# Group-normalised gated projection with residual, then normalised deformable three-by-three convolution

A Trainium2 kernel in raw Bass, and a series of changes to it. Each change is traced through the code, then its result is given.

The first phase walks 64 groups of four channels: the sync engine loads each group, the vector, scalar, tensor and GpSimd engines normalise, project and gate it, and the result goes to `x1_pad` in DRAM. The second phase walks 64 bands of four image rows, in windows of six columns whose source area is 10 by 12 pixels, one pixel per partition (`WPIX` = 120). For each band the offsets are convolved, a matmul with `select` (copied from `chosen`) gives the distance of every tap's sample to every source row and column, and `make_hats` turns the distances into interpolation hats. The scalar engine's queue stores the hats to `hat_rows`, `spread_hats` broadcasts them into `hy_all` and `hx_all`, and `weigh` multiplies them into `weights` for the sampling matmuls. Explicit semaphores order all engines and DMAs, and a flag-guarded path handles offsets that reach too far.

## The inputs

The reference program's inputs, by name, type and shape:

~~~text
x: float32 [2, 128, 128, 128]
L0_conv_Wa: float32 [128, 128]
L0_conv_ba: float32 [128]
L0_conv_Wb: float32 [128, 128]
L0_conv_bb: float32 [128]
L0_conv_Wg: float32 [128, 128]
L0_conv_bg: float32 [128]
L0_conv_Wo: float32 [128, 128]
L0_conv_bo: float32 [128]
L1_conv_w_off: float32 [18, 128, 3, 3]
L1_conv_b_off: float32 [18]
L1_conv_w_def: float32 [128, 128, 3, 3]
~~~

## The kernel

This version passes the check below. Parts that the changes do not touch are left out, as marked.

~~~python
from contextlib import ExitStack
import concourse.bass as bass
from concourse import mybir
IMGS, CH, HH, WW = 2, 128, 128, 128
P = 128
GC = 4
GROUPS = IMGS * CH // GC
GPI = CH // GC
FG = GC * WW
TAPS, NOFF = 9, 18
REACH = 2
MARGIN = REACH + 1
BR, WC = 4, 6
BPI = HH // BR
BANDS = IMGS * BPI
WINDOWS = -(-WW // WC)
LASTC = WW - (WINDOWS - 1) * WC
SRC_R, SRC_C = BR + 2 * MARGIN, WC + 2 * MARGIN
WPIX = SRC_R * SRC_C
PADR = HH + 2 * MARGIN
PADC = (WINDOWS - 1) * WC + SRC_C
BW = BR * WW
PAIRS = WINDOWS // 2
TGROUPS = -(-WINDOWS // 4)
BELOW_ALL = -1e30
EPS = 1e-5
TINY = 1e-30
ALU = mybir.AluOpType
ACT = mybir.ActivationFunctionType
AX = mybir.AxisListType
F32 = mybir.dt.float32
BF16 = mybir.dt.bfloat16
F16 = mybir.dt.float16
I32 = mybir.dt.int32
PART0, PART1, PART2, CONE = 0, 32, 64, 96
CROWS = 4
Y_ROWS, X_ROWS = SRC_R * TAPS, SRC_C * TAPS
RAW_AT = 96
CONST_AT = RAW_AT + NOFF
SUM_ROWS = CONST_AT + 3
TROWS = 3
CHUNK = TROWS * BW
IN_OFF = 16 * 3
IN_SELECT, SELECT_STEPS = 16 * 9, 8
BAND_STEPS, ROW_STEPS = 12, 2 + 4 * TAPS
ABG_STEPS = 11
W_STEPS = 16
FINAL_STEPS = 14
KROWS = CONE + CROWS
AXIS_ROWS = 32
OWN = 3 * TAPS
PIXEL_SCALE, WEIGHT_TOP = 128.0, 8192.0
DEF, OFF = 0, 1
def wait(eng, sem, n):
    if isinstance(n, int) and n <= 0:
        return
    eng.wait_ge(sem, n)
# ... lines 58 to 66 left out
def preact_conv_kernel(nc, x, Wa, ba, Wb, bb, Wg, bg, Wo, bo, w_off, b_off, w_def,
                       ident_d, group_mask_d, select_d, select_all_d, coords_d, out):
    with ExitStack() as ctx:
        def sb(name, shape, dt=F32):
            return ctx.enter_context(nc.sbuf_tensor(name, shape, dt))
        def sem(name):
            return ctx.enter_context(nc.semaphore(name))
        x1_pad = nc.dram_tensor("x1_pad", [IMGS, CH, PADR, PADC], F32, kind="Internal").ap()
        hat_rows = [nc.dram_tensor("hat_y", [2, TROWS, SRC_R, CHUNK], F32, kind="Internal").ap(),
                    nc.dram_tensor("hat_x", [2, TROWS, SRC_C, CHUNK], F32, kind="Internal").ap()]
        pairs = [ctx.enter_context(nc.psum_tensor(f"pair{i}", [P, 2, 512], F32)) for i in range(2)]
        bank = [pairs[0][:, 0], pairs[0][:, 1], pairs[1][:, 0], pairs[1][:, 1]]
        bank += [ctx.enter_context(nc.psum_tensor(f"bank{i}", [P, 512], F32))[:]
                 for i in range(4, 8)]
        XR, BATCH = 8, 4
# ... lines 82 to 109 left out
        XA = 6
# ... lines 111 to 117 left out
        dev, dev2, vare, rstd, nbias = (sb(n, [P, BR2, BATCH])
                                        for n in ("dev", "dev2", "vare", "rstd", "nbias"))
        z = sb("z", [P, 2, PADC, SRC_R])
        xT, aT, gT, bm, gated = (z[:].rearrange("p s w r -> p (s w r)")[:, i * FG:(i + 1) * FG]
                                 for i in range(5))
        x_bo = sb("x_bo", [P, 2, FG])
        hy_all, hx_all = (sb(n, [P, TAPS, BW]) for n in ("hy_all", "hx_all"))
        hy_flat, hx_flat = (t[:].rearrange("p k c -> p (k c)") for t in (hy_all, hx_all))
        x1g = (hy_flat[:, 0:BATCH * GC * PADC]
               .rearrange("p (s f w) -> p s f w", s=BATCH, f=GC))
        pad_rows = hx_flat[:, 0:MARGIN * PADC]
        s6 = sb("s6", [P, BATCH, 6])
        mv1 = sb("mv1", [P, BR2, BATCH, 2])
        mv2 = sb("mv2", [P, GROUPS, 2])
        mg2 = sb("mg2", [P, GROUPS, 2])
        devs = sb("devs", [P, GROUPS])
        devs2 = sb("devs2", [P, GROUPS])
        vare2 = sb("vare2", [P, GROUPS])
        picked = sb("picked", [P, 2, IMGS, GPI])
        stats_c = sb("stats_c", [P, 2, IMGS])
        norm_c = sb("norm_c", [P, 2, IMGS])
        norm_band = sb("norm_band", [P, 2, IMGS, BPI])
        raw = sb("raw", [P, 2, SRC_R * PADC])
        z_hi, z_lo = (sb(n, [P, WW + 2, BR + 2], F16) for n in ("z_hi", "z_lo"))
        offs4 = sb("offs4", [P, BW])
        farthest = sb("farthest", [P, BANDS])
        dist = sb("dist", [P, 2, BW])
        hats = sb("hats", [P, 2, BW])
        w_work = [weights[:, 0].rearrange("p k c -> p (k c)")[:, 0:TAPS * P],
                  weights[:, 0].rearrange("p k c -> p (k c)")[:, TAPS * P:TAPS * (P + NOFF)]]
        w_flat = [w_defs[:].rearrange("p k c -> p (k c)"),
                  w_offs[:].rearrange("p k c -> p (k c)")]
        w_split = [w_work[0].rearrange("p (k c) -> p k c", k=TAPS),
                   w_work[1].rearrange("p (k c) -> p k c", k=TAPS)]
        w_his, w_los = ([both[0][:], both[1][:, :, 0:NOFF]]
                        for both in ((w_hi, woff_hi), (w_lo, woff_lo)))
        zT = sb("zT", [WPIX, 2, WINDOWS, P])
        samples_hi, samples_lo = (sb(n, [P, 2, TAPS, BW], F16)
                                  for n in ("samples_hi", "samples_lo"))
        res = x_bo
        y = sb("y", [P, 2, BW])
        select_all = sb("select_all", [P, NOFF, P], BF16)
        far_band = sb("far_band", [BANDS, 1])
        far_any = sb("far_any", [1, 1])
        flags = sb("flags", [1, BANDS], I32)
        any_flag = sb("any_flag", [1, 1], I32)
        norm_now = sb("norm_now", [P, 2])
        band_row = sb("band_row", [P, 1])
        row_shift = sb("row_shift", [P, 1])
        middle = sb("middle", [NOFF, BW], BF16)
        parts = sb("parts", [P, BW], BF16)
        offs, rest = hy_all[0:NOFF, 0], hy_all[0:NOFF, 1]
        row_in, row_z, row_zT = (hy_all[:, 2, i * P:(i + 1) * P] for i in range(3))
        far_dist, far_hats, far_weights = hx_all[:, 0:2], hx_all[:, 2:4], weights[:, 1, 0]
        samples = weights[:, 0]
        in_f32 = sem("in_f32")
        in_off = sem("in_off")
        in_def = sem("in_def")
        const_set = sem("const_set")
        in_select = sem("in_select")
        select_set = sem("select_set")
        rows_spread = sem("rows_spread")
        rows_copied = sem("rows_copied")
        x_in = [sem(f"x_in{s}") for s in range(XR)]
        x1_out = [sem(f"x1_out{s}") for s in range(BATCH)]
        pad_set = sem("pad_set")
        pad_out = sem("pad_out")
        bn_done = sem("bn_done")
        mv_ready = sem("mv_ready")
# ... lines 187 to 207 left out
        gated_ready = sem("gated_ready")
        o_done = sem("o_done")
        xbo_ready = sem("xbo_ready")
        x1_ready = sem("x1_ready")
        bn2_done = sem("bn2_done")
        mv1_ready = sem("mv1_ready")
        mv2_ready = sem("mv2_ready")
        final = sem("final")
        raw_in = [sem(f"raw_in{s}") for s in range(2)]
        res_in = [sem(f"res_in{s}") for s in range(2)]
        z_ready = sem("z_ready")
        z_hi_ready = sem("z_hi_ready")
        z_lo_ready = sem("z_lo_ready")
        off_done = sem("off_done")
        off_evicted = sem("off_evicted")
        located = sem("located")
        dist_ready = sem("dist_ready")
        reached = sem("reached")
        hat_out = [sem(f"hat_out{s}") for s in range(2)]
        hat_in = [sem(f"hat_in{g}") for g in range(TROWS)]
        hats_ready = sem("hats_ready")
        weights_ready = sem("weights_ready")
        z_turned = sem("z_turned")
        zT_a = sem("zT_a")
        zT_v = sem("zT_v")
        sampled = sem("sampled")
        samples_ready = sem("samples_ready")
        lows_ready = sem("lows_ready")
        scaling = sem("scaling")
        conv_done = sem("conv_done")
        y_ready = sem("y_ready")
        y_out = [sem(f"y_out{s}") for s in range(2)]
        far_step = sem("far_step")
        flags_ready = sem("flags_ready")
        waits_taken = sem("waits_taken")
        band_row_set = sem("band_row_set")
        g_raw_in, g_row_in, g_res_in, g_y_out = (sem(f"g_{n}") for n in ("raw_in", "row_in",
                                                                         "res_in", "y_out"))
        g_off_done, g_row_turned, g_coord_done, g_sampled, g_conv_done = (
            sem(f"g_{n}") for n in ("off_done", "row_turned", "coord_done", "sampled", "conv_done"))
        g_step, g_z_ready, g_coords_ready, g_row_ready, g_zT_ready = (
            sem(f"g_{n}") for n in ("step", "z_ready", "coords_ready", "row_ready", "zT_ready"))
        g_weights_ready, g_added, g_y_ready = (
            sem(f"g_{n}") for n in ("weights_ready", "added", "y_ready"))
        def after_wait(eng):
            eng.sem_inc(waits_taken, 1)
        def general(eng, band, per_band, at_start=None, before_image=None, before_band=None):
            eng.wait_ge(flags_ready, 2)
            needed = eng.value_load(any_flag[:], min_val=0, max_val=1)
            with eng.If(needed != 0):
                if at_start:
                    at_start()
                with eng.Fori(0, IMGS) as img:
                    if before_image:
                        before_image()
# ... lines 263 to 275 left out
        def batch_ahead(g, s):
            if s % BATCH != 2:
                return None
            if isinstance(g, int):
                c = g // BATCH + 1
                return (c, c % BR2) if c < GROUPS // BATCH else None
            return ((g - s) // BATCH + s // BATCH + 1, (s // BATCH + 1) % BR2)
        B_T, B_A, B_B, B_G, B_AB, B_O, B_ST, B_W = range(8)
        B_OFF, B_CONV, B_ZT, B_S = 2, 3, (4, 5), (6, 7)
        def zT_copied(n, g):
            a = sum(1 for h in range(g + 1) if h % 2 == 0)
            v = g + 1 - a
            na = (TGROUPS + 1) // 2
            return n * na + a, n * (TGROUPS - na) + v
        def sampled_pair(b):
            return bank[B_S[b]][:, 0:TAPS * 2 * WC * BR].rearrange("p (k c) -> p k c", k=TAPS)
        ORDER = [(step[0], int(step[1:])) for step in (
            "k0 O0 s0 s1 Q0 k1 s2 T0 k2 s3 H0 T1 T2 k3 s4 T3 s5 T4 k4 T5 c0 s6 c1 z0 k5 s7 "
            "c2 c3 z1 k6 s8 c4 c5 k7 s9 c6 k8 s10 c7 c8").split()]
        def landed(n, u, step):
            return step * (n // 2 + 1) if isinstance(n, int) else (n - u) * (step // 2) + step
        def bands(eng, stages, prologue):
            prologue()
            def band(n, u):
                for kind, j in ORDER:
                    ahead = {"c": -1, "s": 0, "k": 1, "T": 1, "O": 2, "Q": 2, "H": 2, "z": 3}[kind]
                    if isinstance(n, int) and not 0 <= n + ahead < BANDS:
                        continue
                    if kind in stages:
                        stages[kind](n + ahead, (u + ahead) % 2, j)
            over(eng, 3, 4, BANDS + 1, 2, band)
        block = ctx.enter_context(nc.Block())
        @block.sync
        def _(sp):
            def load_x(g, s):
                wait(sp, x_turned, g - XR + 1)
                wait(sp, xbo_ready, g - XR + 1)
                sp.dma_start(xg[:, s, :].rearrange("p (f w) -> p f w", f=GC),
                             x_groups[bass.ds(g, 1)].rearrange("g h f w -> (g h) f w")
                             ).then_inc(x_in[s], 16)
            for g in range(BATCH):
                load_x(g, g)
            for dst, src in ((w_abg[:, 0], Wa), (w_abg[:, 1], Wb), (w_abg[:, 2], Wg), (w_o[:], Wo),
                             (bias_a[:], ba.rearrange("(p a) -> p a", a=1)),
                             (bias_g[:], bg.rearrange("(p a) -> p a", a=1)),
                             (row_b[:], bb.rearrange("(a p) -> a p", a=1)),
                             (row_o[:], bo.rearrange("(a p) -> a p", a=1)),
                             (ident[:], ident_d), (group_mask[:], group_mask_d)):
                sp.dma_start(dst, src).then_inc(in_f32, 16)
            for g in range(BATCH, XR):
                load_x(g, g)
            sp.dma_start(w_offs[:], w_off).then_inc(in_off, 16)
            sp.wait_ge(const_set, 7)
            sp.dma_start(bias_off[0:NOFF, :],
                         b_off.rearrange("(p a) -> p a", a=1)).then_inc(in_off, 16)
            sp.dma_start(parts[CONE:KROWS, :], coords_d).then_inc(in_off, 16)
            sp.dma_start(w_defs[:], w_def).then_inc(in_def, 16)
            sp.dma_start(select_all[:], select_all_d).then_inc(in_def, 16)
            sp.wait_ge(select_set, 2)
            sp.dma_start(ramps[CONST_AT:SUM_ROWS, :], coords_d[0:3]).then_inc(in_select, 16)
            for axis, size in enumerate((SRC_R, SRC_C)):
                used = size * TAPS
                sp.dma_start(chosen[CONST_AT + 1 + axis:CONST_AT + 2 + axis, axis, 0:used],
                             coords_d[0:1, 0:used]).then_inc(in_select, 16)
                for g in range(TROWS):
                    at = g * TROWS * size
                    sp.dma_start(
                        chosen[CONST_AT:CONST_AT + 1, axis, at:at + TROWS * size]
                        .rearrange("p (o k) -> p o k", k=TROWS),
                        select_d[axis * AXIS_ROWS + OWN:axis * AXIS_ROWS + OWN + 1,
                                 g * TROWS:(g + 1) * TROWS, :]
                        .rearrange("p k (c r) -> p c r k", r=SRC_R)
                        [:, 0:(1, SRC_C)[axis], 0:(SRC_R, 1)[axis], :]
                        .rearrange("p c r k -> p (c r) k"),
                        allow_slow_non_contiguous=True).then_inc(in_select, 16)
            sp.wait_ge(pad_set, 1)
            for b in range(IMGS):
                for r in (0, PADR - MARGIN):
                    sp.dma_start(x1_pad[b, :, r:r + MARGIN, :].rearrange("c r w -> c (r w)"),
                                 pad_rows).then_inc(pad_out, 16)
            def store_x1(g, s):
                wait(sp, x1_ready, g + 1)
                sp.dma_start(x1_groups[bass.ds(g, 1), MARGIN:MARGIN + HH]
                             .rearrange("g r f w -> (g r) f w"),
                             x1g[:, s % BATCH]).then_inc(x1_out[s % BATCH], 16)
            def group(g, s):
                if isinstance(g, int) and g == 5:
                    sp.wait_ge(select_set, SELECT_STEPS - 1)
                    sp.dma_start(chosen[RAW_AT:RAW_AT + NOFF], chosen[0:NOFF]
                                 ).then_inc(in_select, 16)
                if not isinstance(g, int) or g + XR < GROUPS:
                    load_x(g + XR, s)
                if not isinstance(g, int) or g > 0:
                    store_x1(g - 1, (s - 1) % XR)
            over(sp, XR, XR, GROUPS, XR, group)
            store_x1(GROUPS - 1, (GROUPS - 1) % XR)
            for s in range(BATCH):
                sp.wait_ge(x1_out[s], 16 * GROUPS // BATCH)
            sp.wait_ge(pad_out, 16 * 2 * IMGS)
            def load_raw(n, s):
                wait(sp, z_ready, n - 1)
                sp.dma_start(raw[:, s, :],
                             x1_pad[bass.ds(n // BPI, 1), :, bass.ds(n % BPI * BR, SRC_R), :]
                             .rearrange("b c r w -> (b c) (r w)")).then_inc(raw_in[s], 16)
            def load_res(n, s):
                wait(sp, y_ready, n - 1)
                sp.dma_start(res[:, s, :].rearrange("p (r w) -> p r w", r=BR),
                             x1_pad[bass.ds(n // BPI, 1), :, bass.ds(n % BPI * BR + MARGIN, BR),
                                    MARGIN:MARGIN + WW]
                             .rearrange("b c r w -> (b c) r w")).then_inc(res_in[s], 16)
            def store_y(n, s):
                wait(sp, y_ready, n + 1)
                sp.dma_start(out_v[bass.ds(n // BPI, 1), :, bass.ds(n % BPI * BW, BW)]
                             .rearrange("b c q -> (b c) q"), y[:, s, :]).then_inc(y_out[s], 16)
            def spread_hats(n, s):
                sp.wait_ge(hat_out[s], landed(n, s, 32))
                for g in range(TROWS):
                    wait(sp, weights_ready, TAPS * (n - 1) + TROWS * (g + 1))
                    rows = [hat_rows[0][s, g].rearrange("(o r) c -> o r c", o=1),
                            hat_rows[1][s, g].rearrange("(r o) c -> r o c", o=1)]
                    for dst, src in zip((hy_flat, hx_flat), rows):
                        sp.dma_start(dst[0:WPIX, g * CHUNK:(g + 1) * CHUNK],
                                     src.broadcast_to([SRC_C, SRC_R, CHUNK])
                                     ).then_inc(hat_in[g], 16)
            load_raw(0, 0)
            load_raw(1, 1)
            load_raw(2, 0)
            spread_hats(0, 0)
            load_raw(3, 1)
            spread_hats(1, 1)
            def band(n, s):
                known = isinstance(n, int)
                if not known or n + 4 < BANDS:
                    load_raw(n + 4, s)
                if not known or n >= 2:
                    store_y(n - 2, s)
                if not known or n < BANDS:
                    load_res(n, s)
                if not known or n + 2 < BANDS:
                    spread_hats(n + 2, s)
            over(sp, 2, 6, BANDS + 2, 2, band)
            for s in range(2):
                sp.wait_ge(y_out[s], 16 * BANDS // 2)
            def far_band_io(img, b, n):
                sp.dma_start(raw[:, 0, :], x1_pad[bass.ds(img, 1), :, bass.ds(b * BR, SRC_R), :]
                             .rearrange("b c r w -> (b c) (r w)")).then_inc(g_raw_in, 16)
                sp.dma_start(res[:, 0, :].rearrange("p (r w) -> p r w", r=BR),
# ... lines 423 to 430 left out
                sp.wait_ge(g_y_ready, n + 1)
                sp.dma_start(out_v[bass.ds(img, 1), :, bass.ds(b * BW, BW)]
                             .rearrange("b c q -> (b c) q"), y[:, 0, :]).then_inc(g_y_out, 16)
                sp.wait_ge(g_y_out, 16 * n + 16)
# ... lines 435 to 438 left out
        def _(pe):
            pe.wait_ge(const_set, 2)
            def spread_rows():
                pe.wait_ge(in_f32, 160)
                nc.tensor.matmul(bank[B_B][:, 0:P], ones_row[:], row_b[:], start=True, stop=True)
                nc.tensor.matmul(bank[B_B][:, P:2 * P], ones_row[:], row_o[:], start=True,
                                 stop=True).then_inc(rows_spread, 1)
            def mean_sum(c, s):
                wait(pe, mv_ready, BATCH * (c + 1))
                wait(pe, vare_ready, c)
                nc.tensor.matmul(bank[B_ST][:, 0:2 * BATCH], average[:],
                                 mv[:, s].rearrange("p g k -> p (g k)"), start=True,
                                 stop=True).then_inc(mean_summed, 1)
            def var_sum(c, s):
                wait(pe, dev2_ready, c + 1)
                nc.tensor.matmul(bank[B_ST][:, 2 * BATCH:3 * BATCH], average[:], dev2[:, s],
                                 start=True, stop=True).then_inc(var_summed, 1)
# ... lines 456 to 465 left out
            def gate(g):
                wait(pe, gated_ready, g + 1)
                wait(pe, x1_ready, g)
                for f in range(GC):
                    mm = nc.tensor.matmul(bank[B_O][:, f * P:(f + 1) * P],
                                          gated[:, f * P:(f + 1) * P], w_o[:],
                                          start=True, stop=True)
                mm.then_inc(o_done, 1)
# ... lines 474 to 537 left out
            gate(GROUPS - 1)
            pe.wait_ge(mv2_ready, GROUPS)
            nc.tensor.matmul(bank[B_ST][:, 0:2 * GROUPS], average[:],
                             mv2[:].rearrange("p g k -> p (g k)"), start=True,
# ... lines 542 to 555 left out
            def locate(n, u, _):
                pe.wait_ge(off_evicted, n + 1)
                wait(pe, dist_ready, n)
                for axis in range(2):
                    mm = nc.tensor.matmul(pairs[0][:, axis, :], select[:, axis, :],
                                          offs4[0:SUM_ROWS, :], start=True, stop=True)
                mm.then_inc(located, 1)
# ... lines 563 to 619 left out
            def offsets(n, u, _):
                wait(pe, z_lo_ready, n + 1)
                wait(pe, off_evicted, n)
                convolve_offset_parts().then_inc(off_done, 1)
            def prologue():
                pe.wait_ge(select_set, SELECT_STEPS)
                pe.wait_ge(scaling, W_STEPS)
                offsets(0, 0, 0)
                for g in range(TGROUPS):
                    turn_windows(0, 0, g)
                locate(0, 0, 0)
                offsets(1, 1, 0)
                locate(1, 1, 0)
# ... lines 633 to 672 left out
        def _(act):
# ... lines 674 to 685 left out
            def high_x(g):
                wait(act, xT_ready, g + 1)
                wait(act, g_done, g)
                nc.scalar.copy(xT_hi[:], xT[:]).then_inc(xT_hi_ready, 1)
# ... lines 690 to 725 left out
            def evict_offsets(n, u, _):
                act.wait_ge(off_done, n + 1)
                wait(act, located, n)
                nc.scalar.activation(offs4[0:CONST_AT, :], bank[B_OFF][0:CONST_AT, :], ACT.Identity,
                                     bias=bias_off[0:CONST_AT, :],
                                     scale=unscale[0:CONST_AT, OFF:OFF + 1]
                                     ).then_inc(off_evicted, 1)
            def distances(n, u, _):
                act.wait_ge(located, n + 1)
                wait(act, hats_ready, n)
                wait(act, reached, n)
                nc.scalar.activation(dist[:], pairs[0][:], ACT.Abs).then_inc(dist_ready, 1)
            def store_hats(n, u, _):
                wait(act, hats_ready, n + 1)
                for axis, rows in enumerate((Y_ROWS, X_ROWS)):
                    act.dma_start(hat_rows[axis][u].rearrange("g r (k c) -> (g r k) c", k=TROWS),
                                  hats[0:rows, axis, :]).then_inc(hat_out[u], 16)
            def copy_samples(n, u, p):
                b = (PAIRS * u + p) % 2
                wait(act, sampled, PAIRS * n + p + 1)
                if p == 0:
                    wait(act, conv_done, n - 1)
                c0, c1 = 2 * p * WC * BR, min(2 * (p + 1) * WC * BR, BW)
                nc.scalar.activation(samples_hi[:, u, :, c0:c1], sampled_pair(b)[:, :, 0:c1 - c0],
                                     ACT.Copy, scale=PIXEL_SCALE).then_inc(samples_ready, 1)
            def copy_windows(n, u, g):
# ... lines 752 to 757 left out
                nc.scalar.copy(zT[:, u, 4 * g:4 * g + c, :].rearrange("p w c -> p (w c)"),
                               bank[B_ZT[0]][0:WPIX, 0:c * P]).then_inc(zT_a, 1)
            def prologue():
                act.wait_ge(select_set, SELECT_STEPS)
                act.wait_ge(scaling, W_STEPS)
                act.wait_ge(final, FINAL_STEPS)
                for half in range(2):
                    make_z(0, 0, half)
                evict_offsets(0, 0, 0)
                for half in range(2):
                    make_z(1, 1, half)
                for g in range(TGROUPS):
                    copy_windows(0, 0, g)
                distances(0, 0, 0)
                evict_offsets(1, 1, 0)
                store_hats(0, 0, 0)
                distances(1, 1, 0)
                store_hats(1, 1, 0)
                for half in range(2):
                    make_z(2, 0, half)
# ... lines 778 to 780 left out
        def _(dve):
# ... lines 782 to 784 left out
            def row_stats(g, s):
                if isinstance(g, int):
                    dve.wait_ge(x_in[s], 16 * (g // XR + 1))
                else:
                    dve.wait_ge(x_in[s], (g - s) * (16 // XR) + 16)
                nc.vector.bn_stats(st6[:, s, :], xg[:, s, :]).then_inc(bn_done, 1)
            def row_means(g, s):
                nc.vector.bn_aggr(mv[:, s // BATCH, s % BATCH, :], st6[:, s, :]).then_inc(mv_ready, 1)
# ... lines 793 to 810 left out
            def norm_bias(c, s):
                dve.wait_ge(rstd_ready, c + 1)
                nc.vector.scalar_tensor_tensor(
                    out=nbias[:, s], in0=mg[:, s, :, 0], scalar=-1.0,
                    in1=rstd[:, s], op0=ALU.mult, op1=ALU.mult).then_inc(nb_ready, 1)
            def add_x(g, s):
# ... lines 817 to 819 left out
                if isinstance(g, int):
                    wait(dve, x1_out[r], 16 * (g // BATCH))
                else:
                    dve.wait_ge(x1_out[r], (g - r) * (16 // BATCH))
                h = x1g[:, r, :, MARGIN:MARGIN + WW]
                nc.vector.tensor_tensor(
# ... lines 826 to 830 left out
            def x1_means(g, s):
                nc.vector.bn_aggr(mv1[:, s // BATCH, s % BATCH, :],
                                  s6[:, s % BATCH, :]).then_inc(mv1_ready, 1)
            def keep_x1_means(g, s):
                dve.wait_ge(mv1_ready, g + 1)
                nc.vector.tensor_copy(
                    mv2[:, bass.ds(g - (BATCH - 1), BATCH), :].rearrange("p g k -> p (g k)"),
                    mv1[:, s // BATCH].rearrange("p g k -> p (g k)")).then_inc(mv2_ready, BATCH)
# ... lines 839 to 866 left out
            def scale_weights(g):
# ... lines 868 to 872 left out
                            out=w_work[j], in0=w_flat[j], scalar=-1.0, in1=w_flat[j],
                            op0=ALU.mult, op1=ALU.max).then_inc(scaling, 1)
                elif g == 3:
                    dve.wait_ge(scaling, 2)
                    for j in (DEF, OFF):
                        nc.vector.tensor_reduce(w_most[:, j:j + 1], w_work[j], AX.X,
                                                ALU.max).then_inc(scaling, 1)
                elif g == 4:
                    dve.wait_ge(select_set, 2)
                    for axis, size in enumerate((SRC_R, SRC_C)):
                        for t in range(TROWS):
                            at = t * TROWS * size
                            ins = nc.vector.tensor_copy(
                                chosen[0:RAW_AT, axis, at:at + TROWS * size]
                                .rearrange("p (o k) -> p o k", k=TROWS),
                                select_all[0:RAW_AT, 2 * t * TROWS:2 * (t + 1) * TROWS, 0:size]
                                .rearrange("p (k d) o -> p d o k", d=2)[:, axis])
                        ins.then_inc(select_set, 1)
                    for q in range(0, RAW_AT, 32):
                        nc.vector.tensor_copy(chosen[q:q + 32, 0, RAW_AT:RAW_AT + NOFF],
                                              ident[q:q + 32, q:q + NOFF]).then_inc(select_set, 1)
                elif g == 5:
                    dve.wait_ge(scaling, 5)
                    nc.vector.tensor_reduce(
                        w_top[:], bank[B_W][0:1, 0:2 * P].rearrange("p (j c) -> p j c", j=2),
                        AX.X, ALU.max).then_inc(scaling, 1)
                elif g == 6:
                    dve.wait_ge(in_select, IN_SELECT + 16)
                    nc.vector.tensor_copy(select[:], chosen[0:SUM_ROWS])
                    nc.vector.tensor_copy(offs4[RAW_AT:SUM_ROWS, :],
                                          ramps[RAW_AT:SUM_ROWS, :]).then_inc(select_set, 1)
                elif g == 7:
                    dve.wait_ge(scaling, 7)
                    nc.vector.tensor_scalar(w_top_all[:], bank[B_W][:, 0:2], TINY, None,
                                            ALU.max).then_inc(scaling, 1)
            for g in range(XA):
# ... lines 909 to 911 left out
                if g == BATCH - 1:
# ... lines 913 to 919 left out
                    nc.vector.memset(chosen[:], 0.0).then_inc(select_set, 1)
                    nc.vector.memset(ramps[:], 0.0).then_inc(select_set, 1)
                    nc.vector.memset(farthest[:], 0.0)
                    nc.vector.memset(minus_one[:], -1.0).then_inc(const_set, 1)
# ... lines 924 to 933 left out
            def group(g, s):
                known = isinstance(g, int)
                ahead = not known or g + XA < GROUPS
                t = (s + XA) % XR
                behind = not known or g > 0
# ... lines 939 to 974 left out
                if known:
                    scale_weights(g)
            over(dve, XR, XR, GROUPS, XR, group)
            last = (GROUPS - 1, (GROUPS - 1) % XR)
            add_x(*last)
            dve.wait_ge(bn2_done, GROUPS)
            x1_means(*last)
            keep_x1_means(*last)
            dve.wait_ge(final, 1)
            nc.vector.tensor_copy(mg2[:].rearrange("p g k -> p (g k)"),
                                  bank[B_ST][:, 0:2 * GROUPS]).then_inc(final, 1)
            dve.wait_ge(final, 2)
            nc.vector.tensor_tensor(devs[:], mv2[:, :, 0], mg2[:, :, 0],
# ... lines 988 to 991 left out
            nc.vector.scalar_tensor_tensor(
                out=vare2[:], in0=bank[B_ST][:, 2 * GROUPS:3 * GROUPS], scalar=EPS,
                in1=mg2[:, :, 1], op0=ALU.add, op1=ALU.add).then_inc(final, 1)
            dve.wait_ge(final, 6)
            for j, per_group in enumerate((vare2[:], mg2[:, :, 0])):
                nc.vector.tensor_tensor(
                    picked[:, j], per_group.rearrange("p (b g) -> p b g", b=IMGS),
                    group_mask[:].rearrange("p (b g) -> p b g", b=1)
                    .broadcast_to([P, IMGS, GPI]), ALU.mult).then_inc(final, 1)
            dve.wait_ge(final, 8)
            for j in range(2):
                nc.vector.tensor_reduce(stats_c[:, j, :], picked[:, j], AX.X,
                                        ALU.add).then_inc(final, 1)
            dve.wait_ge(final, 11)
            nc.vector.scalar_tensor_tensor(
                out=norm_c[:, 1, :], in0=stats_c[:, 1, :], scalar=-1.0, in1=norm_c[:, 0, :],
                op0=ALU.mult, op1=ALU.mult).then_inc(final, 1)
            dve.wait_ge(final, 12)
            for j in range(2):
                nc.vector.tensor_copy(
                    norm_band[:, j],
                    norm_c[:, j, :].rearrange("p (b n) -> p b n", n=1)
                    .broadcast_to([P, IMGS, BPI])).then_inc(final, 1)
            def make_hats(n, u, _):
                dve.wait_ge(dist_ready, n + 1)
                if not isinstance(n, int) or n > 0:
                    dve.wait_ge(hat_out[1 - u], landed(n - 1, 1 - u, 32))
                nc.vector.tensor_scalar(hats[:], dist[:], -1.0, 0.0, ALU.add,
                                        ALU.min).then_inc(hats_ready, 1)
                nc.vector.tensor_reduce(farthest[RAW_AT:CONST_AT, bass.ds(n, 1)],
                                        dist[RAW_AT:CONST_AT, 0, :], AX.X,
                                        ALU.max).then_inc(reached, 1)
            def copy_samples_lo(n, u, p):
                b = (PAIRS * u + p) % 2
                wait(dve, samples_ready, PAIRS * n + p + 1)
                if p == 0:
                    wait(dve, conv_done, n - 1)
                c0, c1 = 2 * p * WC * BR, min(2 * (p + 1) * WC * BR, BW)
                nc.vector.scalar_tensor_tensor(
                    out=samples_lo[:, u, :, c0:c1], in0=sampled_pair(b)[:, :, 0:c1 - c0],
                    scalar=PIXEL_SCALE, in1=samples_hi[:, u, :, c0:c1],
                    op0=ALU.mult, op1=ALU.subtract).then_inc(lows_ready, 1)
            def split_z(n, u, _):
                dve.wait_ge(z_hi_ready, n + 1)
                nc.vector.scalar_tensor_tensor(
                    out=z_lo[:], in0=z[:, u, MARGIN - 1:MARGIN + 1 + WW,
                                       MARGIN - 1:MARGIN + 1 + BR],
                    scalar=PIXEL_SCALE, in1=z_hi[:], op0=ALU.mult,
                    op1=ALU.subtract).then_inc(z_lo_ready, 1)
            def copy_windows(n, u, g):
# ... lines 1042 to 1047 left out
                nc.vector.tensor_copy(zT[:, u, 4 * g:4 * g + c, :].rearrange("p w c -> p (w c)"),
                                      bank[B_ZT[1]][0:WPIX, 0:c * P]).then_inc(zT_v, 1)
            def add_x1(n, u, k):
                if k < TAPS - 1:
# ... lines 1052 to 1064 left out
            def prologue():
                dve.wait_ge(scaling, W_STEPS)
                split_z(0, 0, 0)
                for g in range(TGROUPS):
                    copy_windows(0, 0, g)
                make_hats(0, 0, 0)
                split_z(1, 1, 0)
                make_hats(1, 1, 0)
                split_z(2, 0, 0)
            def split_next(n, u, half):
                if half == 1:
                    split_z(n, u, 0)
# ... lines 1077 to 1092 left out
            def free_row():
                dve.sem_inc(g_row_ready, 1)
            def first_row():
                nc.vector.memset(band_row[:], -1.0 - BR).then_inc(band_row_set, 1)
            def next_row(img, n):
                dve.wait_ge(band_row_set, img + n + 1)
                nc.vector.tensor_scalar(band_row[:], band_row[:], float(BR), None,
                                        ALU.add).then_inc(band_row_set, 1)
                dve.wait_ge(band_row_set, img + n + 2)
                after_wait(dve)
            def far_band_weights(img, b, n):
                steps = n * (BAND_STEPS + HH * ROW_STEPS)
                def step(ins, j, base=None):
                    ins.then_inc(g_step, 1)
                    dve.wait_ge(g_step, (steps if base is None else base) + j)
# ... lines 1108 to 1128 left out
                nc.vector.tensor_copy(parts[PART1:PART1 + NOFF, :],
                                      middle[:]).then_inc(g_coords_ready, 1)
                step(nc.vector.memset(samples[:], 0.0), 11)
                step(nc.vector.tensor_copy(row_shift[:], band_row[:]), 12)
# ... lines 1133 to 1178 left out
        def _(pool):
            pool.wait_ge(const_set, 3)
            def inverse_root(c, s):
                pool.wait_ge(vare_ready, c + 1)
                nc.gpsimd.tensor_tensor(rstd[:, s], vare[:, s], minus_half[:, 0:BATCH],
                                        ALU.pow).then_inc(rstd_ready, 1)
# ... lines 1185 to 1190 left out
            def low_x(g):
                wait(pool, xT_hi_ready, g + 1)
                nc.gpsimd.tensor_tensor(xT_lo[:], xT[:], xT_hi[:],
                                        ALU.subtract).then_inc(xT_lo_ready, 1)
            low_x(0)
            def group(g, s):
                if not isinstance(g, int) or g + 1 < GROUPS:
                    low_x(g + 1)
                if isinstance(g, int):
# ... lines 1200 to 1202 left out
                wait(pool, x1_ready, g - 1)
                nc.gpsimd.tensor_tensor(
                    x_bo[:, s % 2, :].rearrange("p (f w) -> p f w", f=GC),
                    xg[:, s, :].rearrange("p (f w) -> p f w", f=GC),
                    all_o[:].rearrange("p (f l) -> p f l", f=1).broadcast_to([P, GC, P]),
                    ALU.add).then_inc(xbo_ready, 1)
                if batch_ahead(g, s):
                    inverse_root(*batch_ahead(g, s))
                step = g - (GROUPS - XR) if isinstance(g, int) else None
                if step == 0:
                    pool.wait_ge(scaling, 8)
                    nc.gpsimd.tensor_tensor(w_scale[:], w_top_all[:], minus_one[:, 0:2],
                                            ALU.pow).then_inc(scaling, 1)
                elif step == 1:
                    pool.wait_ge(scaling, 9)
                    for j in (DEF, OFF):
                        nc.gpsimd.tensor_scalar(
                            w_work[j], w_flat[j], w_scale[:, j:j + 1], WEIGHT_TOP,
                            ALU.mult, ALU.mult).then_inc(scaling, 1)
                elif step == 2:
                    pool.wait_ge(scaling, 11)
                    for j in (DEF, OFF):
                        nc.gpsimd.tensor_copy(w_his[j], w_split[j]).then_inc(scaling, 1)
                elif step == 3:
                    pool.wait_ge(scaling, 13)
                    for j in (DEF, OFF):
                        nc.gpsimd.tensor_tensor(w_los[j], w_split[j], w_his[j],
                                                ALU.subtract).then_inc(scaling, 1)
                    nc.gpsimd.tensor_scalar(
                        unscale[:], w_top_all[:], 1 / (PIXEL_SCALE * WEIGHT_TOP), None,
                        ALU.mult).then_inc(scaling, 1)
            over(pool, XR, XR, GROUPS, XR, group)
            pool.wait_ge(final, 10)
            nc.gpsimd.tensor_tensor(norm_c[:, 0, :], stats_c[:, 0, :], minus_half[:, 0:IMGS],
                                    ALU.pow).then_inc(final, 1)
            def weigh(n, u, k):
                if k % TROWS == 0:
                    pool.wait_ge(hat_in[k // TROWS], 32 * n + 32)
                if k == 0:
                    wait(pool, sampled, PAIRS * (n - 1))
                nc.gpsimd.tensor_tensor(weights[0:WPIX, u, k, :], hy_all[0:WPIX, k, :],
                                        hx_all[0:WPIX, k, :], ALU.mult).then_inc(weights_ready, 1)
            def prologue():
                for k in range(TAPS):
                    weigh(0, 0, k)
            bands(pool, {"k": weigh}, prologue)
def kernel(x, L0_conv_Wa, L0_conv_ba, L0_conv_Wb, L0_conv_bb, L0_conv_Wg, L0_conv_bg, L0_conv_Wo,
           L0_conv_bo, L1_conv_w_off, L1_conv_b_off, L1_conv_w_def):
    import ml_dtypes
    import numpy as np
    import concourse.bacc as bacc
    from concourse.bass_utils import run_bass_kernel_spmd
    chan = np.arange(CH)
    group_mask = (chan[:, None] // GC == np.arange(GPI)[None]).astype(np.float32)
    select = np.zeros((2 * AXIS_ROWS, TAPS, WPIX), np.float32)
    select_all = np.zeros((P, NOFF, P), np.float32)
    q = np.arange(WPIX)
    for k in range(TAPS):
        for d in range(2):
            j = 2 * k + d
            for p, part in enumerate((PART0, PART1, PART2)):
                select[d * AXIS_ROWS + p * TAPS + k, k] = 1
                select_all[part + j, j] = 1
            shift = (k // 3, k % 3)[d]
            own = (q % SRC_R, q // SRC_R)[d]
            select[d * AXIS_ROWS + OWN, k] = REACH + shift - own
            select[d * AXIS_ROWS + OWN + 1, k] = 1
            select_all[CONE, j] = (0, -1)[d] + shift - (0, 1)[d] * np.arange(P)
            select_all[CONE + (1, 3)[d], j] = 1
    w, r = np.divmod(np.arange(BW), BR)
    coords = np.stack([np.ones(BW), r, w % WC, w]).astype(ml_dtypes.bfloat16)
    arrays = {
        "x": x, "Wa": L0_conv_Wa, "ba": L0_conv_ba, "Wb": L0_conv_Wb, "bb": L0_conv_bb,
        "Wg": L0_conv_Wg, "bg": L0_conv_bg, "Wo": L0_conv_Wo, "bo": L0_conv_bo,
        "w_off": np.asarray(L1_conv_w_off).reshape(NOFF, CH, TAPS).transpose(1, 2, 0),
        "b_off": L1_conv_b_off,
        "w_def": np.asarray(L1_conv_w_def).reshape(P, CH, TAPS).transpose(1, 2, 0),
        "ident": np.eye(P, dtype=np.float32), "group_mask": group_mask,
        "select": select.astype(ml_dtypes.bfloat16),
        "select_all": select_all.astype(ml_dtypes.bfloat16), "coords": coords,
    }
    arrays = {f"in_{n}": np.ascontiguousarray(a) for n, a in arrays.items()}
    nc = bacc.Bacc("TRN2", target_bir_lowering=False, num_devices=1)
    args = [nc.dram_tensor(n, a.shape, mybir.dt.from_np(a.dtype), kind="ExternalInput").ap()
            for n, a in arrays.items()]
    out = nc.dram_tensor("out", (IMGS, CH, HH, WW), F32, kind="ExternalOutput").ap()
# ... lines 1289 to 1291 left out
~~~

## The check

Each version is built for the chip and then run in the instruction-level simulator with its race detector on. The run must end, and the outputs must be finite and agree with the reference within bounds. A version can fail by a data race (a PSUM bank conflict among them), a semaphore race, a deadlock, NaN or inf, wrong values, a read of memory that it has not written, or a refusal by the build. The simulator fills memory that was never written with NaN and refuses most reads of bytes that still belong to an earlier tile.

## Change 1, to the kernel above

~~~diff
--- before.py
+++ after.py
@@ -16,6 +16,7 @@
 WINDOWS = -(-WW // WC)
 LASTC = WW - (WINDOWS - 1) * WC
 SRC_R, SRC_C = BR + 2 * MARGIN, WC + 2 * MARGIN
+NEAR_C = WC + 2 * REACH
 WPIX = SRC_R * SRC_C
 PADR = HH + 2 * MARGIN
 PADC = (WINDOWS - 1) * WC + SRC_C
@@ -226,6 +227,7 @@
         hat_out = [sem(f"hat_out{s}") for s in range(2)]
         hat_in = [sem(f"hat_in{g}") for g in range(TROWS)]
         hats_ready = sem("hats_ready")
+        hats_cleared = sem("hats_cleared")
         weights_ready = sem("weights_ready")
         z_turned = sem("z_turned")
         zT_a = sem("zT_a")
@@ -342,10 +344,9 @@
                     sp.dma_start(
                         chosen[CONST_AT:CONST_AT + 1, axis, at:at + TROWS * size]
                         .rearrange("p (o k) -> p o k", k=TROWS),
-                        select_d[axis * AXIS_ROWS + OWN:axis * AXIS_ROWS + OWN + 1,
-                                 g * TROWS:(g + 1) * TROWS, :]
-                        .rearrange("p k (c r) -> p c r k", r=SRC_R)
-                        [:, 0:(1, SRC_C)[axis], 0:(SRC_R, 1)[axis], :]
+                        select_d[axis * AXIS_ROWS + OWN:axis * AXIS_ROWS + OWN + 1]
+                        .rearrange("p (k g) (c r) -> p g c r k", g=TROWS, r=SRC_R)
+                        [:, g, 0:(1, SRC_C)[axis], 0:(SRC_R, 1)[axis], :]
                         .rearrange("p c r k -> p (c r) k"),
                         allow_slow_non_contiguous=True).then_inc(in_select, 16)
             sp.wait_ge(pad_set, 1)
@@ -392,14 +393,16 @@
                 for g in range(TROWS):
                     wait(sp, weights_ready, TAPS * (n - 1) + TROWS * (g + 1))
                     rows = [hat_rows[0][s, g].rearrange("(o r) c -> o r c", o=1),
-                            hat_rows[1][s, g].rearrange("(r o) c -> r o c", o=1)]
+                            hat_rows[1][s, g, g:g + NEAR_C].rearrange("(r o) c -> r o c", o=1)]
                     for dst, src in zip((hy_flat, hx_flat), rows):
-                        sp.dma_start(dst[0:WPIX, g * CHUNK:(g + 1) * CHUNK],
-                                     src.broadcast_to([SRC_C, SRC_R, CHUNK])
+                        sp.dma_start(dst[g * SRC_R:(g + NEAR_C) * SRC_R,
+                                         g * CHUNK:(g + 1) * CHUNK],
+                                     src.broadcast_to([NEAR_C, SRC_R, CHUNK])
                                      ).then_inc(hat_in[g], 16)
             load_raw(0, 0)
             load_raw(1, 1)
             load_raw(2, 0)
+            sp.wait_ge(hats_cleared, 2)
             spread_hats(0, 0)
             load_raw(3, 1)
             spread_hats(1, 1)
@@ -885,8 +888,8 @@
                             ins = nc.vector.tensor_copy(
                                 chosen[0:RAW_AT, axis, at:at + TROWS * size]
                                 .rearrange("p (o k) -> p o k", k=TROWS),
-                                select_all[0:RAW_AT, 2 * t * TROWS:2 * (t + 1) * TROWS, 0:size]
-                                .rearrange("p (k d) o -> p d o k", d=2)[:, axis])
+                                select_all[0:RAW_AT, :, 0:size]
+                                .rearrange("p (k g d) o -> p g d o k", g=TROWS, d=2)[:, t, axis])
                         ins.then_inc(select_set, 1)
                     for q in range(0, RAW_AT, 32):
                         nc.vector.tensor_copy(chosen[q:q + 32, 0, RAW_AT:RAW_AT + NOFF],
@@ -1012,6 +1015,11 @@
                     norm_band[:, j],
                     norm_c[:, j, :].rearrange("p (b n) -> p b n", n=1)
                     .broadcast_to([P, IMGS, BPI])).then_inc(final, 1)
+            dve.wait_ge(pad_out, 16 * 2 * IMGS)
+            nc.vector.memset(hx_flat, 0.0).then_inc(hats_cleared, 1)
+            for r in range(BATCH):
+                dve.wait_ge(x1_out[r], 16 * GROUPS // BATCH)
+            nc.vector.memset(hy_flat, 0.0).then_inc(hats_cleared, 1)
             def make_hats(n, u, _):
                 dve.wait_ge(dist_ready, n + 1)
                 if not isinstance(n, int) or n > 0:
@@ -1240,7 +1248,8 @@
                     pool.wait_ge(hat_in[k // TROWS], 32 * n + 32)
                 if k == 0:
                     wait(pool, sampled, PAIRS * (n - 1))
-                nc.gpsimd.tensor_tensor(weights[0:WPIX, u, k, :], hy_all[0:WPIX, k, :],
+                tap = k % TROWS * TROWS + k // TROWS
+                nc.gpsimd.tensor_tensor(weights[0:WPIX, u, tap, :], hy_all[0:WPIX, k, :],
                                         hx_all[0:WPIX, k, :], ALU.mult).then_inc(weights_ready, 1)
             def prologue():
                 for k in range(TAPS):
~~~

The change regroups the taps in `chosen` by horizontal shift, loads only `NEAR_C` columns of each group's hats over buffers zeroed once, and stores weights through `tap`. Two things are to be checked: whether every hat in `hat_x` outside columns `g` to `g + NEAR_C` is zero on the near path, and whether the memsets of `hx_flat` and `hy_flat` follow the last `pad_rows` and `x1g` reads.

In `chosen`, group `t` and place `k` take entry 6k + 2t + axis of `select_all`, which is tap 3k + t, and the `CONST_AT` row takes the same tap of `select_d`. Every tap of group g thus has horizontal shift g, and its x coordinate is w % 6 + g + 2 + dx. With |dx| at most `REACH` = 2 this lies from g to g + 9. `make_hats` forms min(dist - 1, 0), which is zero at distance 1 or more, so columns below g and from g + 10 on are zero. The ten loaded columns fill partitions 10g to 10g + 99, and slot 3g + k goes to `tap` = 3k + g.

Four DMAs read `pad_rows`, bringing `pad_out` to 64, and the vector engine waits for 64 before clearing `hx_flat`. The 64 stores of `x1g` bring each of four `x1_out` semaphores to 256, and all four waits precede the memset of `hy_flat`. Each memset adds one to `hats_cleared`, and `sp.wait_ge(hats_cleared, 2)` precedes the first `spread_hats`. The rows left unloaded hold zeros when `weigh` multiplies them.

Verdict: it passes the check.

Result: the version passed the check.

## Change 2, on top of change 1

~~~diff
--- before.py
+++ after.py
@@ -402,7 +402,6 @@
             load_raw(0, 0)
             load_raw(1, 1)
             load_raw(2, 0)
-            sp.wait_ge(hats_cleared, 2)
             spread_hats(0, 0)
             load_raw(3, 1)
             spread_hats(1, 1)
~~~

The change removes the sync engine's wait on `hats_cleared` before the first `spread_hats`, while both memsets still increment it. Two things are to be checked: whether the chain from `make_hats` through `hats_ready` and `hat_out` orders the first writes of `spread_hats` after both memsets, and whether `weigh`, waiting on `hat_in`, reads the rows that no DMA loads only after they are zeroed.

On the vector engine both memsets stand before the prologue, which runs `split_z(0, 0, 0)` and the window copies and only then `make_hats(0, 0, 0)`. The Trainium skill's PSUM page calls that queue strict FIFO, and its VectorE page reports a stale read between two consecutive ops, which one intervening op removes. `split_z` is such an op, and `make_hats` waits for `dist_ready`, which follows `split_z`'s `z_lo_ready` through `offsets`, `evict_offsets`, `locate` and `distances`, so the zeros have landed when `make_hats` raises `hats_ready` to 1. `store_hats(0, 0, 0)` waits for that value, and its two DMAs bring `hat_out[0]` to 32. `spread_hats(0, 0)` waits for `landed(0, 0, 32)` = 32 before any write to `hy_flat` or `hx_flat`. The first spread thus follows both memsets without the removed line.

`weigh` waits for `hat_in[k // TROWS]` of 32n + 32, which two DMAs of 16 each supply from behind that same wait. The rows that no DMA loads are partitions 100 to 119 for group 0, 0 to 9 and 110 to 119 for group 1, and 0 to 19 for group 2. They were zeroed before `hats_ready` reached 1, so `weigh` reads zeros there.

Verdict: it passes the check.

Result: the version passed the check.

## Change 3, on top of change 1

~~~diff
--- before.py
+++ after.py
@@ -888,8 +888,8 @@
                             ins = nc.vector.tensor_copy(
                                 chosen[0:RAW_AT, axis, at:at + TROWS * size]
                                 .rearrange("p (o k) -> p o k", k=TROWS),
-                                select_all[0:RAW_AT, :, 0:size]
-                                .rearrange("p (k g d) o -> p g d o k", g=TROWS, d=2)[:, t, axis])
+                                select_all[0:RAW_AT, 2 * t * TROWS:2 * (t + 1) * TROWS, 0:size]
+                                .rearrange("p (k d) o -> p d o k", d=2)[:, axis])
                         ins.then_inc(select_set, 1)
                     for q in range(0, RAW_AT, 32):
                         nc.vector.tensor_copy(chosen[q:q + 32, 0, RAW_AT:RAW_AT + NOFF],
~~~

The change fills `chosen[0:RAW_AT]` from three consecutive taps of `select_all` per group, while the `CONST_AT` row still takes every third tap of `select_d`. Two things are to be checked: whether each column of `chosen` names the same tap in its `select_all` rows and its `CONST_AT` row, and whether that tap is the one `weigh` addresses through `tap`.

The copy into `chosen[0:RAW_AT]` takes entries 6t to 6t + 5 of `select_all` as "(k d)", so place `k` of group `t` selects entry 2(3t + k) + axis, the offset of tap 3t + k. The `CONST_AT` row views `select_d` as "(k g)" and takes tap 3k + g. The two agree only where group equals place, in three of nine slots. Rows `RAW_AT` to `CONST_AT - 1` are filled from `chosen[0:NOFF]` and repeat the first choice.

Slot 1 is group 0, place 1. Its offset rows name tap 1, while its constant is 2 + shift - own with the shift (1, 0) of tap 3. `weigh` stores slot 1 at `tap` = 3, which agrees with the constant and not with the offset.

Tap 3 is therefore sampled at its own grid point moved by the offset of tap 1. The same exchange of offsets strikes the pairs 1 and 3, 2 and 6, and 5 and 7. Group g still has horizontal shift g, so the ten loaded columns cover the hats and every weight is finite. Six taps interpolate at displaced points, and the convolution returns wrong values.

Verdict: it gives wrong values.

Result: the version gave wrong values.

~~~text
output 0 (2, 128, 128, 128): relative error 1.234e-01 (under 2e-2 is asked for); farthest at (0, 113, 62, 119): -2.8421452045440674 for -4.345547676086426
~~~

## Change 4, to the kernel above

~~~diff
--- before.py
+++ after.py
@@ -342,10 +342,9 @@
                     sp.dma_start(
                         chosen[CONST_AT:CONST_AT + 1, axis, at:at + TROWS * size]
                         .rearrange("p (o k) -> p o k", k=TROWS),
-                        select_d[axis * AXIS_ROWS + OWN:axis * AXIS_ROWS + OWN + 1,
-                                 g * TROWS:(g + 1) * TROWS, :]
-                        .rearrange("p k (c r) -> p c r k", r=SRC_R)
-                        [:, 0:(1, SRC_C)[axis], 0:(SRC_R, 1)[axis], :]
+                        select_d[axis * AXIS_ROWS + OWN:axis * AXIS_ROWS + OWN + 1]
+                        .rearrange("p (k g) (c r) -> p g c r k", g=TROWS, r=SRC_R)
+                        [:, g, 0:(1, SRC_C)[axis], 0:(SRC_R, 1)[axis], :]
                         .rearrange("p c r k -> p (c r) k"),
                         allow_slow_non_contiguous=True).then_inc(in_select, 16)
             sp.wait_ge(pad_set, 1)
~~~

The change makes the DMA that fills the `CONST_AT` row of `chosen` take every third tap of `select_d` per group instead of three consecutive taps. Two things are to be checked: whether the rearranged `select_d` view matches its destination slice in shape for both axes, and whether each column's tap in the `CONST_AT` row equals its tap in `chosen[0:RAW_AT]`, copied from `select_all`.

`select_d` for one row has shape [1, 9, 120], and "p (k g) (c r) -> p g c r k" makes it [1, 3, 12, 10, 3]. Taking `g`, the view is [1, 1, 10, 3] for axis 0 and [1, 12, 1, 3] for axis 1, merged to [1, 10, 3] and [1, 12, 3]. The destination slices hold 30 and 36 columns, split by `k=TROWS` into the same shapes. The transfers match, and each still adds 16 to `in_select`.

The new view puts tap 3k + g in place `k` of group g. `chosen[0:RAW_AT]` takes entries 6t to 6t + 5 of `select_all`, so there the same column selects the offset of tap 3t + k. They differ wherever group and place differ. Column g = 0, k = 1 adds the offset of tap 1 to the constants of tap 3, whose shift is (1, 0) instead of (0, 1).

`weigh` stores slot 1 in slot 1 of `weights`, so tap 1 samples one row lower and one column further left than it should. Taps 1 and 3, 2 and 6, and 5 and 7 all take each other's grid positions. Six taps of nine read the wrong pixels, and the output is finite but wrong.

Verdict: it gives wrong values.

Result: the version gave wrong values.

~~~text
output 0 (2, 128, 128, 128): relative error 3.020e-01 (under 2e-2 is asked for); farthest at (0, 46, 89, 26): 1.9714462757110596 for -0.7386730909347534
~~~
